# A change to a kernel

A Trainium2 kernel in raw Bass. Each change is traced through the code before it is run; then its result is given, and at the end why.

## The inputs

The reference program's inputs, by name, type and shape:

~~~text
x: float32 [50000, 64]
src: int32 [25000]
dst: int32 [25000]
edge_attr_2: float32 [25000, 2]
edge_attr_3: float32 [25000, 3]
L0_gnn_W1: float32 [25, 64, 64]
L0_gnn_root1: float32 [64, 64]
L0_gnn_bias1: float32 [64]
L0_gnn_W2: float32 [25, 64, 64]
L0_gnn_root2: float32 [64, 64]
L0_gnn_bias2: float32 [64]
L1_gnn_Wd1: float32 [3, 64]
L1_gnn_bd1: float32 [64]
L1_gnn_g1: float32 [64]
L1_gnn_b1: float32 [64]
L1_gnn_Wd2: float32 [64, 64]
L1_gnn_bd2: float32 [64]
L1_gnn_g2: float32 [64]
L1_gnn_b2: float32 [64]
L1_gnn_W1: float32 [64, 64]
L1_gnn_W2: float32 [64, 64]
L1_gnn_W3: float32 [64, 64]
~~~

## The kernel

This version passes the check below. Parts that the changes do not touch are left out, as marked.

~~~python
from contextlib import ExitStack
import concourse.bass as bass
from concourse import mybir
F32 = mybir.dt.float32
BF16 = mybir.dt.bfloat16
I32 = mybir.dt.int32
ALU = mybir.AluOpType
ACT = mybir.ActivationFunctionType
AX = mybir.AxisListType.X
P = 128
C = 64
K = 5
TPG = 4
EG = TPG * P
# ... lines 15 to 21 left out
SLOTS = 4
# ... lines 23 to 26 left out
class Group:
# ... lines 28 to 40 left out
    def slot(self, slots):
        return self.off % slots
# ... lines 43 to 48 left out
    def within(self, n, first=0):
        return self.h is not None or first <= self.off < n
# ... lines 51 to 58 left out
def wait(eng, steps, g, name=None):
    value = steps.at(g, name)
    if not isinstance(value, int) or value > 0:
        eng.wait_ge(steps.sem, value)
def wait_fill(eng, sems, g, per):
    value = g.uses(per, len(sems))
    if not isinstance(value, int) or value > 0:
        eng.wait_ge(sems[g.slot(len(sems))], value)
def build(nc, a, out):
    E = a["src"].shape[0]
    N = a["x"].shape[0]
    EGROUPS = -(-E // EG)
    NGROUPS = -(-N // NG)
    assert EGROUPS == NGROUPS and EGROUPS % 2 == 1
    G = EGROUPS
# ... lines 74 to 82 left out
    with ExitStack() as ctx:
# ... lines 84 to 91 left out
        def signals(prefix, names):
            return {n: steps(f"{prefix}_{n}", n) for n in names.split()}
# ... lines 94 to 106 left out
        Wd1 = sb("Wd1blocks", [4 * MT, MT, C])
        Wd2 = sb("Wd2blocks", [P, 2, C])
        bd2 = sb("bd2r", [P, 1, C])
        mcol = {n: sb(f"{n}c", [P, 1]) for n in ("g1", "b1", "g2", "b2")}
        wsum = sb("wsum", [P, 2, MT])
        spread = sb("spread", [P, 2, P])
        centre = sb("centre", [P, P])
        means = sb("means", [P, P])
        eps_col = sb("eps_col", [P, 1])
        Wqk = sb("Wqk", [P, 2, C])
        Wv = sb("Wv", [P, 2, C])
        srcI = sb("srcI", [P, TILES], I32)
        dstI = sb("dstI", [P, TILES], I32)
        thirdI = sb("thirdI", [P, TILES], I32)
        rowI = sb("rowI", [P, TILES], I32)
        idxI = sb("idxI", [P, TILES], I32)
        outI = sb("outI", [P, TILES], I32)
        A01 = sb("A01", [P, 2, TILES, K])
        A0, A1 = A01[:, 0], A01[:, 1]
        E3x = sb("E3x", [P, MG * MT, 4])
        DT = sb("DT", [P, MG * MT // 2, P])
        ends_cut = [sb(f"ends_cut{i}", [C, EG], BF16) for i in (0, 1)]
        begins_cut = [sb(f"begins_cut{i}", [P, EG + 2], BF16) for i in range(SLOTS)]
        arena = sb("arena", [P, ARENA])
        class Arena:
            def __init__(self, start=0):
                self.at = start
            def take(self, shape, dt=F32):
                n = 1
                for d in shape[1:]:
                    n *= d
                words = n // 2 if dt == BF16 else n
                v = arena[0:shape[0], self.at:self.at + words]
                self.at += words
                assert self.at <= ARENA
                if dt != F32:
                    v = v.bitcast(dt)
                if len(shape) == 2:
                    return v
                if len(shape) == 3:
                    return v.rearrange("p (a b) -> p a b", a=shape[1])
                return v.rearrange("p (a b c) -> p a b c", a=shape[1], b=shape[2])
        first = Arena()
        rows_i = first.take([P, 4, 2 * P], I32)
        rows_f = first.take([P, 4, 2 * P])
        rows_r = first.take([P, 2, 2 * P], BF16)
        ends_r = first.take([P, 2 * P])
        begins_r = first.take([P, 2 * P])
        ea2 = first.take([P, 2, P * 2])
        ea3 = first.take([P, 2, P * 3])
        vcol = sb("vcol", [P, 2, TILES])
        knots = sb("knots", [P, K + 1])
        mc = DT.rearrange("p t e -> p (t e)").rearrange("p (t c) -> p t c", c=C)
        mst = sb("mst", [P, 3, MG * MT])
        e3s = [sb(f"e3s{i}", [P, MT * 4]) for i in (0, 1)]
        gath = [sb(f"gath{i}", [P, TPG, 2, ROW]) for i in range(SLOTS)]
        gidx = [sb(f"gidx{i}", [P, 2 * TPG], I32) for i in range(SLOTS)]
        sidx = [sb(f"sidx{i}", [P, TPG], I32) for i in (0, 1)]
        srow = [sb(f"srow{i}", [P, TPG, U]) for i in (0, 1)]
        lnc = sb("lnc", [P, 2 * TPG, C])
        lnq = sb("lnq", [P, 2 * TPG, C])
        a0r = sb("a0r", [P, TPG, K])
        jst = sb("jst", [P, 5, TPG + NPP])
        msg = sb("msg", [P, TPG, C])
        nhT = sb("nhT", [P, 4 * P])
        nst = sb("nst", [P, 4, NPP])
        conv_mem = Arena()
        nx = [conv_mem.take([P, NPP, U]) for _ in (0, 1)]
        nt = [conv_mem.take([P, NPP, ROW]) for _ in (0, 1)]
        no = [conv_mem.take([P, NPP, U]) for _ in (0, 1)]
        nln, nq, nh = (conv_mem.take([P, NPP, C]) for _ in range(3))
        mlp_mem = Arena(conv_mem.at)
        V = conv_mem.take([P, TPG, K * C])
        ZT = [conv_mem.take([P, KC, P]) for _ in (0, 1)]
        Z = [conv_mem.take([P, TPG, KC * P]) for _ in (0, 1)]
        agg = [conv_mem.take([C, EG]) for _ in (0, 1)]
        ehT = conv_mem.take([P, 4 * P])
        be = [conv_mem.take([P, TPG, 2 * C]) for _ in (0, 1)]
        mx = [mlp_mem.take([P, MT * C]) for _ in (0, 1)]
        mg = [mlp_mem.take([P, MT * C]) for _ in (0, 1)]
# ... lines 187 to 193 stand in the diff
        XR, rstd = (att_mem.take([P, EG]) for _ in (0, 1))
        pp, d0, rise = (att_mem.take([P, EG]) for _ in range(3))
        held = [att_mem.take([P, EG + 1]) for _ in (0, 1)]
        sums = [att_mem.take([P, EG]) for _ in (0, 1)]
        rec = att_mem.take([P, TPG, C])
        XT = [att_mem.take([P, EG]) for _ in (0, 1)]
        mx3 = [att_mem.take([P, MT * C]) for _ in (0, 1)]
        squares = lnq.rearrange("p t c -> p (t c)")
        turns = []
        for b, width in ((0, P), (1, ROWS1)):
            cols = slice(b * P, b * P + width)
            for q, t in ((0, srcI), (1, dstI), (2, outI), (3, thirdI)):
                turns.append((rows_f[:, q, b * P:b * P + P], t[:, cols]))
            for c in (0, 1):
                turns.append((ea2[:, b, :].rearrange("t (p c) -> t c p", c=2)[:, c], vcol[:, c, cols]))
            for c in (0, 1, 2):
                turns.append((ea3[:, b, :].rearrange("t (p c) -> t c p", c=3)[:, c], E3x[:, cols, c]))
        PREP = 10
        COLS = len(turns)
        ROW_LOADS = 16 * 19
        MLP_WEIGHTS = 16 * (2 + 1 + 2 * len(mcol))
        WEIGHTS = 16 * (2 * (K + 3) + 6)
        bank = [ctx.enter_context(nc.psum_tensor(f"bank{i}", [P, 512], F32)) for i in range(8)]
        s_mem = sem("memsets")
        s_rows = sem("rows_loaded")
        s_w1 = sem("Wd1_loaded")
        s_mw = sem("mlp_weights_loaded")
        s_w = sem("weights_loaded")
        s_id = sem("ident_built")
        s_prep = sem("rows_prepared")
        s_tr = sem("rows_turned")
        s_col = sem("columns_stored")
        s_hat = sem("hats_made")
        s_neg = sem("W2_negated")
        s_wc = sem("weights_centred")
        s_rst = sem("restarts_written")
        s_zero, s_m0 = sem("T1_zeroed"), sem("M2_first_row_zeroed")
        s_iota, s_cm = sem("row_numbers_made"), sem("centring_made")
        pool_gate, pe_gate, sp_gate = sem("pool_gate"), sem("pe_gate"), sem("sp_gate")
        block = ctx.enter_context(nc.Block())
        def each(eng, step, before, after, n=G, ahead=2, first=0):
            middle = first + 3
            rounds = max(0, (n - ahead - middle) // UNROLL)
            for g in range(first - before, middle):
                step(Group(None, g))
            if rounds:
                with eng.Fori(0, rounds) as h:
                    for g in range(middle, middle + UNROLL):
                        step(Group(h, g))
            for g in range(middle + UNROLL * rounds, n + after):
                step(Group(None, g))
        def tiles_of(t, g):
            return t[:, bass.ds(g.times(TPG), TPG)]
        def back_tiles_of(t, g):
            return t[:, bass.ds(g.from_end(G, TPG), TPG)]
        def half_of(g):
            return slice(g.parity * TPG, g.parity * TPG + TPG)
        m1 = signals("mlp1", "copy turn turned product square keep var")
        m2 = signals("mlp2", "norm turn gelu product keep square var")
        m3 = signals("mlp3", "norm turn gelu")
        s_mvar, s_mroot = sem("mlp_variances"), sem("mlp_roots")
        def end_of(eng, steps_, n=G):
            eng.wait_ge(steps_.sem, n * len(steps_.names))
        def conv_sems(n):
            s = {
                "nload": pair(f"c{n}_nload"), "nstore": pair(f"c{n}_nstore"), "cut": pair(f"c{n}_cut"),
                "z": steps(f"c{n}_z", "z0 z1 z2 z3"), "turn": steps(f"c{n}_turn", "t0 t1 t2 t3"), "prod": steps(f"c{n}_prod", "m0 m1 m2 m3"),
                "zt": steps(f"c{n}_zt", "zt0 zt1 zt2 zt3"), "comb": steps(f"c{n}_comb", "v0 v1 v2 v3 pair quad msg"),
                "npe": steps(f"c{n}_npe", "nt nr"), "out": steps(f"c{n}_out", "out" if n == 1 else "acc out"),
                **signals(f"c{n}", "mt agg at row xn nts"),
            }
            if n == 1:
                s.update(signals("c1", "gidx sidx rowid esum ecen esq evar nsum ncen nsq nvar root a0r"))
                s["gathered"], s["scattered"] = pair("c1_gathered"), pair("c1_scattered")
                s["xstore"] = pair("c1_xstore")
                s["norm"] = steps("c1_norm", "mean eps rstd")
            else:
                s.update(signals("c2", "h idx et ets er"))
                s["gathered"] = [sem(f"c2_gathered_{i}") for i in range(SLOTS)]
                s["gidx"] = steps("c2_gidx", "src dst")
                s["base"] = steps("c2_base", "acc out")
                s["mstore"], s["tstore"], s["bstore"] = pair("c2_mstore"), pair("c2_tstore"), pair("c2_bstore")
            return s
        cs = {1: conv_sems(1), 2: conv_sems(2)}
        at = {
            "gathered": [sem(f"a_gathered_{i}") for i in range(SLOTS)], "scattered": pair("a_scattered"),
            "x1": steps("a_x1", "src dst"), "rstd": steps("a_rstd", "ln exp"),
            "bload": pair("a_bload"), "rload": pair("a_rload"), "cut": [sem(f"a_cut_{i}") for i in range(SLOTS)],
            "q": steps("a_q", "q1 q2"),
            "s1": steps("a_s1", "carry max rise"), "exp": steps("a_exp", "fall p gain d0"),
            "s2": steps("a_s2", "pv scan"), "fin": steps("a_fin", "rec y out"),
            **signals("a", "gidx sidx xt xr ce sq var xts rt full ft"),
# ... lines 286 to 293 left out
        def _(sp):
# ... lines 295 to 332 left out
            def load_ends(s, n):
                wait(sp, s["agg"], n - 2)
                sp.sem_inc(sp_gate, 1)
                sp.dma_start(ends_cut[n.parity][:, :],
                             ends_d[bass.ds(n.from_end(G, EG), EG)].rearrange("(a e) -> a e", a=1).broadcast_to([C, EG]))\
# ... lines 338 to 342 left out
            def step1(g):
                if (g + 2).within(G):
# ... lines 345 to 349 left out
                    rows, p = node_rows(a["x"], n)
                    sp.dma_start(nx[n.parity][0:p, :, 0:C], rows).then_inc(s["nload"][n.parity], 16)
                if (g + 1).within(G):
# ... lines 353 to 356 left out
                    rows, p = node_rows(T1n, n)
                    sp.dma_start(rows[:, :, 2 * U:ROW], nx[n.parity][0:p]).then_inc(s["xstore"][n.parity], 16)
                if g.within(G):
                    wait(sp, s["out"], g, "out")
                    sp.sem_inc(sp_gate, 1)
                    rows, p = node_rows(T1n, g)
                    sp.dma_start(rows[:, :, U:2 * U], no[g.parity][0:p]).then_inc(s["nstore"][g.parity], 16)
# ... lines 364 to 368 left out
            def step2(g):
                if (g - 2).within(G):
# ... lines 371 to 373 left out
                    sp.dma_start(M2[bass.ds(n.from_end(G, EG, 1), EG)].rearrange("(t p) c -> p t c", p=P),
                                 srow[n.parity][:, :, 0:C]).then_inc(t["mstore"][n.parity], 16)
                if (g - 1).within(G):
# ... lines 377 to 379 left out
                    rows, p = node_rows(out, n)
                    sp.dma_start(rows, no[n.parity][0:p, :, 0:C]).then_inc(t["nstore"][n.parity], 16)
                if (g + 1).within(G):
# ... lines 383 to 387 left out
                    rows, p = node_rows(T1n, n)
                    sp.dma_start(nt[n.parity][0:p], rows).then_inc(t["nload"][n.parity], 16)
                if (g - 1).within(G):
# ... lines 391 to 393 left out
                    sp.dma_start(MT2[:, bass.ds(n.from_end(G, EG), EG)], agg[n.parity]).then_inc(t["tstore"][n.parity], 16)
                if (g + 1).within(G):
                    load_ends(t, g + 1)
                if g.within(G):
                    wait(sp, t["base"], g, "out")
                    sp.sem_inc(sp_gate, 1)
                    sp.dma_start(B2[bass.ds(g.from_end(G, EG), EG)].rearrange("(t p) c -> p t c", p=P),
# ... lines 401 to 404 left out
            def step3(g):
                if (g + 2).within(G):
                    n = g + 2
                    wait(sp, at["full"], n - 2)
                    sp.sem_inc(sp_gate, 1)
                    sp.dma_start(runs[n.parity][:, :], MT2[:, bass.ds(n.times(EG), EG)]).then_inc(at["rload"][n.parity], 16)
                    wait(sp, at["s1"], n - SLOTS, "max")
                    sp.sem_inc(sp_gate, 1)
                    sp.dma_start(begins_cut[n.slot(SLOTS)][:, :],
                                 begins_d[bass.ds(n.times(EG), EG + 2)].rearrange("(a e) -> a e", a=1).broadcast_to([P, EG + 2]))\
                        .then_inc(at["cut"][n.slot(SLOTS)], 16)
                if (g + 1).within(G):
                    n = g + 1
                    wait(sp, at["x1"], n - 2, "dst")
                    sp.sem_inc(sp_gate, 1)
                    sp.dma_start(b2[n.parity], B2[bass.ds(n.times(EG), EG)].rearrange("(t p) c -> p t c", p=P))\
# ... lines 421 to 423 left out
        def _(pool):
# ... lines 425 to 447 left out
            def gather(slot, table, k, width, done):
                for j in range(TPG):
                    pool.indirect_dma_start(
                        out=gath[slot][:, j, k, 0:width], out_offset=None, in_=table,
                        in_offset=bass.IndirectOffsetOnAxis(gidx[slot][:, k * TPG + j:k * TPG + j + 1], 0),
                    ).then_inc(done[slot], 16)
# ... lines 454 to 482 left out
            def step(g):
                n = g + 3
                if n.within(G):
                    wait(pool, t["gidx"], n, "dst")
                    wait(pool, t["base"], n - SLOTS, "acc")
                    wait(pool, t["idx"], n - SLOTS)
                    pool.sem_inc(pool_gate, 1)
                    gather(n.slot(SLOTS), T1n, 0, ROW, t["gathered"])
                    gather(n.slot(SLOTS), T1n, 1, ROW, t["gathered"])
# ... lines 492 to 495 left out
            def step(g):
                if (g + 3).within(G):
                    n = g + 3
                    wait(pool, at["gidx"], n)
                    wait(pool, at["x1"], n - SLOTS, "src")
                    pool.sem_inc(pool_gate, 1)
                    gather(n.slot(SLOTS), M2, 0, C, at["gathered"])
                if (g - 1).within(G):
                    n = g - 1
                    wait(pool, at["sidx"], n)
                    wait(pool, at["fin"], n, "out")
# ... lines 507 to 511 left out
        def _(act):
# ... lines 513 to 527 left out
            def gidx2(g):
                wait_fill(act, cs[2]["gathered"], g - SLOTS, 32 * TPG)
                for k, t in ((0, srcI), (1, dstI)):
                    act.activation(gidx[g.slot(SLOTS)][:, k * TPG:(k + 1) * TPG], back_tiles_of(t, g), ACT.Copy)\
# ... lines 532 to 584 left out
            def conv(n):
                s = cs[n]
                def step(g):
# ... lines 588 to 593 left out
                    if n == 2 and (g + 3).within(G, SLOTS):
# ... lines 595 to 608 left out
                    if n == 2 and g.within(G):
                        wait_fill(act, s["gathered"], g, 32 * TPG)
                        act.activation(back_tiles_of(idxI, g), gath[g.slot(SLOTS)][:, :, 0, C], ACT.Copy)\
# ... lines 612 to 651 left out
            for g in range(SLOTS):
# ... lines 653 to 655 left out
            def copy_gidx(g):
                wait_fill(act, at["gathered"], g - SLOTS, 16 * TPG)
                act.activation(gidx[g.slot(SLOTS)][:, 0:TPG], tiles_of(idxI, g), ACT.Copy).then_inc(at["gidx"].sem, 1)
            for i in range(SLOTS):
                wait_fill(act, cs[2]["gathered"], Group(None, G - SLOTS + i), 32 * TPG)
            end_of(act, cs[2]["idx"])
            for g in range(SLOTS):
# ... lines 663 to 672 left out
            def step(g):
# ... lines 674 to 682 left out
                if (g + 3).within(G, SLOTS):
# ... lines 684 to 707 left out
        def _(pe):
            pe.wait_ge(s_id, 2)
            pe.wait_ge(s_prep, PREP)
            for n, (v, _) in enumerate(turns):
# ... lines 712 to 800 left out
                        mm = pe.matmul(bank[7][:, q * P:q * P + P], nhT[:, q * P:q * P + P], root[n - 1][:, :],
                                       start=True, stop=True)
                    mm.then_inc(s["npe"].sem, 1)
                def turn_ends(g):
                    wait(pe, s["h"], g)
                    wait(pe, s["nts"], g - 1)
                    pe.sem_inc(pe_gate, 1)
                    for j in range(TPG):
                        tr = pe.transpose(bank[6][:, j * P:j * P + P],
                                          (lnc, lnq)[g.parity][:, 2 * j:2 * j + 2, :].rearrange("p t c -> p (t c)"), ident[:, :])
                    tr.then_inc(s["et"].sem, 1)
                def end_roots(g):
                    wait(pe, s["ets"], g)
                    wait(pe, s["out"], g - 1, "acc")
                    for j in range(TPG):
                        mm = pe.matmul(bank[7][:, j * P:j * P + P], ehT[:, j * P:j * P + P], root[1][:, :],
                                       start=True, stop=True)
                    mm.then_inc(s["er"].sem, 1)
                def turn_back(e):
                    wait(pe, s["agg"], e)
                    wait(pe, s["row"], e - 1)
                    pe.sem_inc(pe_gate, 1)
                    for j in range(TPG):
                        tr = pe.transpose(bank[5][:, j * C:j * C + C], agg[e.parity][:, j * P:j * P + P],
                                          ident[0:C, 0:C])
                    tr.then_inc(s["at"].sem, 1)
                def step(g):
                    if g.within(G):
                        product(g, 0)
                        if n == 2:
                            turn_ends(g)
                    if (g - 1).within(G):
                        turn_messages(g - 1)
                    if g.within(G):
                        turn_z(g, 2)
                        product(g, 1)
                        if n == 1:
                            turn_nodes(g)
                        else:
                            end_roots(g)
                        turn_z(g, 3)
                        product(g, 2)
                        if n == 2:
                            turn_nodes(g)
                    if (g + 1).within(G):
                        turn_z(g + 1, 0)
                    if g.within(G):
                        if n == 1:
                            node_roots(g)
                        product(g, 3)
                        if n == 2:
                            node_roots(g)
                    if (g + 1).within(G):
                        turn_z(g + 1, 1)
                    if (g - 1).within(G):
                        turn_back(g - 1)
                each(pe, step, 1, 1)
            pe.wait_ge(s_w, WEIGHTS)
            pe.wait_ge(s_neg, 1)
            pe.wait_ge(s_cm, 4)
            conv(1)
            layer2(*LAYER2[1])
            conv(2)
            each(pe, lambda g: turn_chunk(g, m3, mx3), 0, 0, MG)
            end_of(pe, m3["gelu"], MG)
            def offsets(e, b, reader, name):
                wait(pe, at[reader], e - 2, name)
                pairs = DT[:, bass.ds(e.times(TPG // 2), TPG // 2), :]
                for j in (0, 1):
                    pe.matmul(bank[b + e.parity].rearrange("p (t h e) -> p h t e", h=2, e=P)[:, j],
                              spread[:, j, :], pairs, start=(j == 0), stop=False, skip_group_check=True)
            def step(g):
                if g.within(G):
                    wait(pe, at["xts"], g)
                    for b, W in ((2, Wqk), (4, Wv)):
                        pe.matmul(bank[b + g.parity][:, :], W[:, :, :].rearrange("p t c -> p (t c)"),
                                  XT[g.parity][:, :], start=False, stop=True, skip_group_check=True)\
                            .then_inc(at["q"].sem, 1)
                if (g + 1).within(G):
                    e = g + 1
# ... lines 881 to 887 stand in the diff
                    offsets(e, 2, "s1", "rise")
                    wait(pe, at["xr"], e)
                    pe.matmul(bank[0][:, :], centre[:, :], XR[:, :], start=True, stop=True).then_inc(at["ce"].sem, 1)
                    offsets(e, 4, "s2", "pv")
                    wait(pe, at["sq"], e)
                    wait(pe, at["rstd"], e - 1, "ln")
                    pe.sem_inc(pe_gate, 1)
                    pe.matmul(bank[7][:, :], means[:, :], squares, start=True, stop=True).then_inc(at["var"].sem, 1)
                if (g + 2).within(G):
                    e = g + 2
                    wait(pe, at["full"], e)
                    wait(pe, at["x1"], e - 1, "dst")
                    pe.sem_inc(pe_gate, 1)
                    for j in range(TPG):
                        tr = pe.transpose(bank[1][:, j * C:j * C + C], full[e.parity][:, j * P:j * P + P],
                                          ident[0:C, 0:C])
                    tr.then_inc(at["ft"].sem, 1)
                if g.within(G):
                    wait(pe, at["s2"], g, "scan")
                    wait(pe, at["fin"], g - 1, "y")
                    pe.sem_inc(pe_gate, 1)
                    for j in range(TPG):
                        tr = pe.transpose(bank[6][:, j * P:j * P + P], sums[g.parity][:, j * P:j * P + P],
                                          ident[:, :])
                    tr.then_inc(at["rt"].sem, 1)
            each(pe, step, 2, 0)
        @block.vector
        def _(dve):
            V_ = nc.vector
            V_.memset(pad16[:, :], 0.0)
            V_.memset(srow[0][:, :, C:U], 0.0)
            V_.memset(srow[1][:, :, C:U], 0.0)
            V_.memset(rows_i[:, 0], 0).then_inc(s_mem, 1)
            V_.memset(rows_i[:, 1], int(SKIP)).then_inc(s_mem, 1)
            V_.memset(rows_i[:, 2:4], -1).then_inc(s_mem, 1)
            V_.memset(ea2[:, :, :], 0.0).then_inc(s_mem, 1)
            V_.memset(ea3[:, :, :], 0.0).then_inc(s_mem, 1)
            for t in (Wk[0][C:P, KC - 1], Wk[1][C:P, KC - 1], root[0][:, :], root[1][:, :],
                      Wd1[:, :, :], Wd2[:, :, :], Wv[:, :, :], spread[:, :, :]):
                V_.memset(t, 0.0)
            for k in range(K):
                V_.memset(knots[:, k:k + 1], -float(k))
            V_.memset(knots[:, K:K + 1], 1.0)
            V_.memset(E3x[:, :, :], 1.0).then_inc(s_mem, 1)
            V_.memset(zero[:, :], 0.0).then_inc(s_mem, 1)
            n = 0
            def prep(ins):
                nonlocal n
                ins.then_inc(s_prep, 1)
                n += 1
            dve.wait_ge(s_rows, ROW_LOADS)
            dve.wait_ge(s_mem, 7)
            prep(V_.tensor_copy(rows_f[:, 0], rows_i[:, 0]))
            prep(V_.tensor_scalar(rows_f[:, 1], rows_i[:, 1], float(N - 1), None, ALU.min))
            prep(V_.tensor_tensor(begins_r, rows_i[:, 1], rows_i[:, 2], ALU.not_equal))
            dve.wait_ge(s_prep, n)
            prep(V_.tensor_scalar(rows_r[:, 0], begins_r, RESTART, None, ALU.mult))
            prep(V_.tensor_tensor(ends_r, rows_i[:, 1], rows_i[:, 3], ALU.is_equal))
            dve.wait_ge(s_prep, n)
            prep(V_.tensor_scalar(rows_r[:, 1], ends_r, -RESTART, RESTART, ALU.mult, ALU.add))
            prep(V_.scalar_tensor_tensor(out=rows_f[:, 2], in0=ends_r, scalar=SKIP, in1=rows_i[:, 1],
                                         op0=ALU.mult, op1=ALU.add))
            prep(V_.scalar_tensor_tensor(out=rows_f[:, 3], in0=begins_r, scalar=-SKIP, in1=rows_i[:, 1],
                                         op0=ALU.mult, op1=ALU.add))
            dve.wait_ge(s_prep, n)
            prep(V_.tensor_scalar(rows_f[:, 3], rows_f[:, 3], SKIP, None, ALU.add))
            dve.wait_ge(s_prep, n)
            prep(V_.tensor_scalar(rows_f[:, 3], rows_f[:, 3], 3.0, None, ALU.mult))
            assert n == PREP
            for k, (_, dest) in enumerate(turns):
                dve.wait_ge(s_tr, k + 1)
                width = dest.shape[1]
                V_.tensor_copy(dest, bank[k % 8][:, 0:width]).then_inc(s_col, 1)
            dve.wait_ge(s_col, len(turns))
            dve.wait_ge(s_w1, 16 * 2 * MT)
            def centre_weights(n, w, p, b):
                total, mean = wsum[0:p, 0, 0:b], wsum[0:p, 1, 0:b]
                if n:
                    dve.wait_ge(s_wc, 3 * n)
                V_.tensor_reduce(total, w[:, :, :], AX, ALU.add).then_inc(s_wc, 1)
# ... lines 968 to 970 left out
                V_.tensor_tensor(w[:, :, :], w[:, :, :], mean.unsqueeze(2).broadcast_to([p, b, C]), ALU.add)\
# ... lines 972 to 977 left out
            def var(g, s):
                wait(dve, s["square"], g)
                V_.tensor_reduce(mst[:, 0, bass.ds(g.times(MT), MT)], mq[g.parity][:, :, :], AX, ALU.add)\
                    .then_inc(s["var"].sem, 1)
            def roots(s, n):
                end_of(dve, s["var"], MG)
                V_.tensor_scalar(mst[:, 1, :], mst[:, 0, :], 1.0 / C, EPS, ALU.mult, ALU.add).then_inc(s_mvar, 1)
                dve.wait_ge(s_mroot, n)
                V_.reciprocal(mst[:, 1, :], mst[:, 2, :]).then_inc(s_mem, 1)
# ... lines 987 to 1029 left out
            def layer2(first, last):
                def step(g):
                    if (g + 2).within(last, first):
                        norm(g + 2, m2, mx)
                    if g.within(last, first):
                        wait(dve, m2["product"], g)
                        V_.tensor_tensor(chunk_of(mc, g), as_chunk(bank[2 + g.parity][:, :]),
                                         bd2[:, :, :].broadcast_to([P, MT, C]), ALU.add).then_inc(m2["keep"].sem, 1)
# ... lines 1038 to 1041 left out
            def conv(n):
# ... lines 1043 to 1050 left out
                def sum_ends(g):
# ... lines 1052 to 1054 left out
                    rows = gath[g.slot(SLOTS)].rearrange("p t e c -> p (t e) c")
                    V_.tensor_tensor((lnc, lnq)[g.parity][:, :, :], rows[:, :, 0:C], rows[:, :, U:U + C], ALU.add)\
# ... lines 1057 to 1073 left out
                def scan(g):
# ... lines 1075 to 1080 left out
                    V_.tensor_tensor_scan(agg[g.parity][:, ::-1], ends_cut[g.parity][:, ::-1],
                                          bank[4][0:C, ::-1], agg[1 - g.parity][:, 0:1], ALU.add, ALU.max)\
# ... lines 1083 to 1090 left out
                def add_pairs(g):
                    wait(dve, s["comb"], g, "v3")
                    V_.tensor_tensor(V[:, :, 0:2 * C], V[:, :, 0:2 * C], V[:, :, 2 * C:4 * C], ALU.add)\
                        .then_inc(s["comb"].sem, 1)
                def add_quads(g):
                    wait(dve, s["comb"], g, "pair")
                    V_.tensor_tensor(V[:, :, 0:C], V[:, :, 0:C], V[:, :, C:2 * C], ALU.add)\
                        .then_inc(s["comb"].sem, 1)
                def add_last(g):
                    wait(dve, s["comb"], g, "quad")
                    wait(dve, s["mt"], g - 1)
                    V_.tensor_tensor(msg[:, :, :], V[:, :, 0:C], V[:, :, 4 * C:5 * C], ALU.add)\
                        .then_inc(s["comb"].sem, 1)
                def node_in(g):
# ... lines 1105 to 1110 left out
                    else:
                        wait_fill(dve, s["nload"], g, 16)
                        wait(dve, s["npe"], g - 1, "nt")
                        V_.tensor_tensor(nh[:, :, :], nt[g.parity][:, :, 0:C], nt[g.parity][:, :, U:U + C], ALU.add)\
                            .then_inc(s["xn"].sem, 1)
                def node_out(g):
# ... lines 1117 to 1120 left out
                    if n == 2:
                        V_.tensor_tensor(o, r, nt[g.parity][:, :, 2 * U:2 * U + C], ALU.add).then_inc(s["out"].sem, 1)
                        wait(dve, s["out"], g, "acc")
                        r = o
                    V_.tensor_tensor(o, r, bias[n - 1][:, :].unsqueeze(1).broadcast_to([P, NPP, C]), ALU.add)\
                        .then_inc(s["out"].sem, 1)
                def base_out(g):
# ... lines 1128 to 1131 left out
                    rows = gath[g.slot(SLOTS)].rearrange("p t e c -> p (t e) c")
                    V_.tensor_tensor(o, r, rows[:, :, 2 * U:2 * U + C], ALU.add).then_inc(s["base"].sem, 1)
                    wait(dve, s["base"], g, "acc")
                    V_.tensor_tensor(o, o, bias[1][:, :].unsqueeze(1).broadcast_to([P, NPP, C]), ALU.add)\
                        .then_inc(s["base"].sem, 1)
                def sums(g):
                    wait(dve, s["norm"], g - 1, "eps")
                    if g.within(G):
                        wait_fill(dve, s["gathered"], g, 16 * TPG)
                        V_.tensor_reduce(jsum[:, 0:TPG], gath[g.parity][:, :, 0, 0:C], AX, ALU.add)\
                            .then_inc(s["esum"].sem, 1)
                    if (g - 1).within(G):
                        wait_fill(dve, s["nload"], g - 1, 16)
                        V_.tensor_reduce(jsum[:, TPG:], nx[1 - g.parity][:, :, 0:C], AX, ALU.add)\
# ... lines 1146 to 1154 left out
                def centre_rows(g):
                    wait(dve, s["norm"], g, "mean")
                    if g.within(G):
                        wait(dve, s["z"], g - 2, "z3")
                        V_.tensor_tensor(lnc[:, half_of(g), :], gath[g.parity][:, :, 0, 0:C],
                                         jmean[:, 0:TPG].unsqueeze(2).broadcast_to([P, TPG, C]), ALU.add)\
                            .then_inc(s["ecen"].sem, 1)
                    if (g - 1).within(G):
                        wait(dve, s["xn"], g - 2)
                        V_.tensor_tensor(nln[:, :, :], nx[1 - g.parity][:, :, 0:C],
                                         jmean[:, TPG:].unsqueeze(2).broadcast_to([P, NPP, C]), ALU.add)\
                            .then_inc(s["ncen"].sem, 1)
                def variances(g):
                    if g.within(G):
                        wait(dve, s["esq"], g)
                        V_.tensor_reduce(jsum[:, 0:TPG], lnq[:, 0:TPG, :], AX, ALU.add).then_inc(s["evar"].sem, 1)
                    if (g - 1).within(G):
                        wait(dve, s["nsq"], g - 1)
                        V_.tensor_reduce(jsum[:, TPG:], nq[:, :, :], AX, ALU.add).then_inc(s["nvar"].sem, 1)
                def plus_eps(g):
                    if g.within(G):
                        wait(dve, s["evar"], g)
                    if (g - 1).within(G):
                        wait(dve, s["nvar"], g - 1)
                    V_.tensor_scalar(jv, jsum, 1.0 / C, EPS, ALU.mult, ALU.add).then_inc(s["norm"].sem, 1)
                def step(g):
                    now, ahead = g.within(G), (g + 1).within(G)
                    e = g + 2
                    stats = n == 1 and (e.within(G) or ahead)
                    def roots():
                        if stats:
                            wait(dve, s["root"], e)
                            V_.reciprocal(jy, jt).then_inc(s["norm"].sem, 1)
                    if now and n == 1:
                        node_in(g)
                    if ahead and n == 1:
                        scaled(g + 1)
                    if now:
                        weigh(g, 0)
                    if ahead and n == 2:
                        sum_ends(g + 1)
                    if stats:
                        sums(e)
                    if ahead:
                        spread_z(g + 1, 0)
                    if stats:
                        mean(e)
                    if ahead:
                        spread_z(g + 1, 1)
                    if stats:
                        centre_rows(e)
                    if now:
                        weigh(g, 1)
                        if n == 2:
                            node_in(g)
                    if (g - 1).within(G):
                        scan(g - 1)
                    if now and n == 2:
                        base_out(g)
                    if stats:
                        variances(e)
                    if ahead:
                        spread_z(g + 1, 2)
                    if stats:
                        plus_eps(e)
                    if now:
                        weigh(g, 2)
                    if ahead:
                        spread_z(g + 1, 3)
                    if now:
                        weigh(g, 3)
                    roots()
                    if now:
                        add_pairs(g)
                        add_quads(g)
                        add_last(g)
                        node_out(g)
                each(dve, step, 2, 1)
            dve.wait_ge(s_w, WEIGHTS)
            dve.wait_ge(s_hat, 2 * K)
            conv(1)
            end_of(dve, cs[1]["comb"])
            layer2(*LAYER2[1])
            end_of(dve, m2["var"], MG)
            conv(2)
            roots(m2, 2)
            each(dve, lambda g: norm(g, m3, mx3), 0, 0, MG)
            V_.memset(held[1][:, EG:EG + 1], RESTART).then_inc(s_mem, 1)
            V_.memset(full[1][:, EG - 1:EG], 0.0).then_inc(s_mem, 1)
            V_.memset(sums[1][:, EG - 1:EG], 0.0).then_inc(s_mem, 1)
            dve.wait_ge(s_mem, 14)
            s1, s2, fin = at["s1"], at["s2"], at["fin"]
            def hold_full(g):
                wait_fill(dve, at["rload"], g, 16)
                wait_fill(dve, at["cut"], g, 16)
                wait(dve, at["ft"], g - 2)
                wait(dve, at["full"], g - 1)
                V_.tensor_tensor_scan(full[g.parity][:, :], begins_cut[g.slot(SLOTS)][0:C, 0:EG], runs[g.parity][:, :],
                                      full[1 - g.parity][:, EG - 1:EG], ALU.add, ALU.max).then_inc(at["full"].sem, 1)
# ... lines 1254 to 1261 stand in the diff
                V_.tensor_tensor(X[:, :, 0, :], bank[1][:, 0:TPG * C].rearrange("p (t c) -> p t c", c=C),
                                 b2[g.parity][:, :, C:2 * C], ALU.add).then_inc(at["x1"].sem, 1)
            def normalise(g):
                wait(dve, at["rstd"], g, "exp")
                wait(dve, at["q"], g - 2, "q2")
                V_.scalar_tensor_tensor(out=XT[g.parity][:, :], in0=bank[0][:, :], scalar=0.0, in1=rstd[:, :],
                                        op0=ALU.max, op1=ALU.mult).then_inc(at["xts"].sem, 1)
            def next_cut(g):
                return begins_cut[g.slot(SLOTS)][:, 1:EG + 1]
            def running_max(g):
                now, before = held[g.parity], held[1 - g.parity]
                wait(dve, s1, g - 1, "rise")
                V_.tensor_copy(now[:, 0:1], before[:, EG:EG + 1]).then_inc(s1.sem, 1)
                wait(dve, s1, g, "carry")
                wait(dve, at["q"], g, "q1")
                V_.tensor_tensor_scan(now[:, 1:EG + 1], bank[2 + g.parity][:, :], next_cut(g), now[:, 0:1],
                                      ALU.max, ALU.add).then_inc(s1.sem, 1)
            def above_held(g):
                wait(dve, s1, g, "max")
                wait(dve, at["exp"], g - 1, "gain")
                V_.tensor_tensor(rise[:, :], bank[2 + g.parity][:, :], held[g.parity][:, 0:EG], ALU.subtract)\
                    .then_inc(s1.sem, 1)
            def weigh_values(g):
                wait(dve, at["exp"], g, "p")
                wait(dve, at["q"], g, "q2")
                V_.tensor_tensor(pp[C:P, :], pp[C:P, :], bank[4 + g.parity][C:P, :], ALU.mult).then_inc(s2.sem, 1)
            def running_sums(g):
                wait(dve, s2, g, "pv")
                wait(dve, at["exp"], g, "d0")
                wait(dve, at["rt"], g - 2)
                V_.tensor_tensor_scan(sums[g.parity][:, :], d0[:, :], pp[:, :], sums[1 - g.parity][:, EG - 1:EG],
                                      ALU.mult, ALU.add).then_inc(s2.sem, 1)
            output = bank[6][:, :].rearrange("p (t h c) -> p t h c", h=2, c=C)
            def reciprocal(g):
                wait(dve, at["rt"], g)
                wait(dve, fin, g - 1, "out")
                V_.reciprocal(rec[:, :, :], output[:, :, 0, :]).then_inc(fin.sem, 1)
            def finish(g):
                wait(dve, fin, g, "rec")
                V_.tensor_tensor(rec[:, :, :], rec[:, :, :], output[:, :, 1, :], ALU.mult).then_inc(fin.sem, 1)
# ... lines 1302 to 1326 stand in the diff
        "L0_gnn_root2", "L0_gnn_bias2", "L1_gnn_Wd1", "L1_gnn_bd1", "L1_gnn_g1", "L1_gnn_b1", "L1_gnn_Wd2",
        "L1_gnn_bd2", "L1_gnn_g2", "L1_gnn_b2", "L1_gnn_W1", "L1_gnn_W2", "L1_gnn_W3"]
def kernel(**inputs):
    import numpy as _np
    import concourse.bacc as _bacc
    from concourse import mybir as _mybir
    from concourse.bass_utils import run_bass_kernel_spmd as _run
    nc = _bacc.Bacc("TRN2", target_bir_lowering=False, num_devices=1)
    arrays, args = {}, {}
    for name in _INS:
        v = _np.ascontiguousarray(inputs[name])
        arrays[f"in_{name}_dram"] = v
        args[name] = nc.dram_tensor(f"in_{name}_dram", v.shape, _mybir.dt.from_np(v.dtype), kind="ExternalInput").ap()
    shape = arrays["in_x_dram"].shape
    out = nc.dram_tensor("out_0_dram", shape, _mybir.dt.float32, kind="ExternalOutput").ap()
    build(nc, args, out)
    r = _run(nc, [arrays], core_ids=[0])
    return r.results[0]["out_0_dram"]
~~~

## The check

Each version is built for the chip and then run in the instruction-level simulator with its race detector on. The run must end, and the outputs must be finite and agree with the reference within bounds. A version can fail by a data race, a semaphore race, a deadlock, NaN or inf, wrong values, a read of memory that it has not written, or a refusal by the build. The simulator fills memory that was never written with NaN and refuses most reads of bytes that still belong to an earlier tile.

## Change 1, to the kernel above

~~~diff
--- before.py
+++ after.py
@@ -187,7 +187,7 @@
         mq = [lnc, lnq]
         e3T = [nhT[0:4 * MT, i * P:i * P + P] for i in (0, 1)]
         att_mem = Arena()
-        x1 = [att_mem.take([P, 2 * TPG, C]) for _ in (0, 1)]
+        x1 = [att_mem.take([P, 2 * TPG, C]) for _ in range(SLOTS)]
         b2 = [att_mem.take([P, TPG, 2 * C]) for _ in (0, 1)]
         runs = [att_mem.take([C, EG]) for _ in (0, 1)]
         full = [att_mem.take([C, EG]) for _ in (0, 1)]
@@ -881,7 +881,7 @@
                     wait(pe, at["x1"], e, "dst")
                     wait(pe, at["xts"], e - 1)
                     pe.sem_inc(pe_gate, 1)
-                    rows = x1[e.parity].rearrange("p (t e) c -> p t (e c)", e=2)
+                    rows = x1[e.slot(SLOTS)].rearrange("p (t e) c -> p t (e c)", e=2)
                     for j in range(TPG):
                         tr = pe.transpose(bank[0][:, j * P:j * P + P], rows[:, j], ident[:, :])
                     tr.then_inc(at["xt"].sem, 1)
@@ -1254,8 +1254,8 @@
             def x1_ends(g):
                 wait_fill(dve, at["gathered"], g, 16 * TPG)
                 wait_fill(dve, at["bload"], g, 16)
-                X = x1[g.parity].rearrange("p (t e) c -> p t e c", e=2)
-                wait(dve, fin, g - 2, "out")
+                X = x1[g.slot(SLOTS)].rearrange("p (t e) c -> p t e c", e=2)
+                wait(dve, fin, g - SLOTS, "out")
                 V_.tensor_tensor(X[:, :, 1, :], gath[g.slot(SLOTS)][:, :, 0, 0:C], b2[g.parity][:, :, 0:C], ALU.add)\
                     .then_inc(at["x1"].sem, 1)
                 wait(dve, at["ft"], g)
@@ -1302,25 +1302,26 @@
                 wait(dve, fin, g, "y")
                 wait_fill(dve, at["scattered"], g - 2, 16 * TPG)
                 V_.tensor_tensor(srow[g.parity][:, :, 0:C], rec[:, :, :],
-                                 x1[g.parity].rearrange("p (t e) c -> p t e c", e=2)[:, :, 0, :], ALU.add)\
+                                 x1[g.slot(SLOTS)].rearrange("p (t e) c -> p t e c", e=2)[:, :, 0, :], ALU.add)\
                     .then_inc(fin.sem, 1)
             def step(g):
                 now = g.within(G)
-                if (g - 1).within(G):
-                    reciprocal(g - 1)
                 if now:
                     normalise(g)
-                if (g - 1).within(G):
-                    finish(g - 1)
                 if (g + 1).within(G):
                     x1_ends(g + 1)
                 if now:
                     running_max(g)
                     above_held(g)
+                if (g - 1).within(G):
+                    reciprocal(g - 1)
+                if now:
+                    weigh_values(g)
+                if (g - 1).within(G):
+                    finish(g - 1)
                 if (g + 2).within(G):
                     hold_full(g + 2)
                 if now:
-                    weigh_values(g)
                     running_sums(g)
             each(dve, step, 2, 1)
 _INS = ["x", "src", "dst", "edge_attr_2", "edge_attr_3", "L0_gnn_W1", "L0_gnn_root1", "L0_gnn_bias1", "L0_gnn_W2",
~~~

### Trace

1. Hunks in order.
 - `x1` grows from 2 to `SLOTS` = 4 buffers in `att_mem`, so `b2`, `runs`, `full` and all later attention views move up.
 - The PE transpose into `bank[0]` reads `x1[e.slot(SLOTS)]`.
 - `x1_ends` writes that slot, and its wait becomes `fin` of g - 4, "out".
 - The last add of `finish` reads the slot view.
 - In DVE `step`, `reciprocal(g-1)` moves after `above_held(g)`, `finish(g-1)` moves after `weigh_values(g)`, and `weigh_values(g)` now precedes `hold_full(g+2)`.

2. Space. Each `x1` takes 8*64 = 512 words, so growth is 1024 words (4 KiB) inside the arena. `bank` chunks of 512 with C = 64 imply MT = 8. The attention total is now 2048+1024+1024+1024+1024+1536+1026+1024+256+1024+1024 = 12034 words, formerly 11010. The test is `assert self.at <= ARENA`. `ARENA` is in left-out lines, so no limit can be formed. This remains an open risk, not a finding.

3. Do the moved views hit live conv data? Taking U as about 65, conv places `agg` near 8488-9512, `ehT` to 10024 and `be` to 11048.
 - The memset of `held[1]`'s last column now hits word 8705. The old `sums[1]` memset hit that same word, with no DVE wait between the two memsets, so the ordering is the same as for the old write.
 - `sums[1]` now hits 9729, in `ehT`. PE read that before `er`, ahead of the base output of conv 2.
 - `full[1]` hits 5119, in `ZT`, whose product reads precede the `comb` steps.
 - `mx3` moves to 11010-12034 and overlaps `be` less than before.
 - `XT` now covers `be`. Its first write follows a `bload` of B2, which must follow the B2 stores. The SP transition lines are left out.
 No printed conflict appears.

4. Is each slot written before it is read? `x1_ends(0)` at step -1 writes slot 0, then group 1 slot 1, 2 slot 2, 3 slot 3. PE does `wait(pe, at["x1"], e, "dst")` before reading the slot of e. `finish(e)` reads the same slot. A middle trip, g = 7: `x1_ends(8)` writes slot 0, last used by group 4. It waits for `fin` of 4, "out", finished in DVE step 5. PE's transpose of group 4 lies behind that result through `q`, the scans and `rt`. `finish(6)` reads slot 2, untouched until `x1_ends(10)`. Loop slots use `g.off % slots`, the same rule as `gath[g.slot(SLOTS)]` in the same loop. The new lag closes this.

5. Would the old lag of two have been too short? In step g, `x1_ends(g+1)` now runs before `finish(g-1)`. With parity it would wait for an "out" later in its own queue. The lag is now g + 1 - 4 = g - 3, so that cycle does not exist.

6. Can `reciprocal(g-1)` block? It needs `rt(g-1)`, the end of PE step g-1, which needs the scan of g-1 and `fin` "y" of g-2. Both were issued in DVE step g-1. PE then issues q(g), which `running_max(g)` needs and for which `normalise(g)` has supplied `xts`.

7. Can `weigh_values(g)` before `hold_full(g+2)` lock? It needs `exp` "p" of g and q2 of g. PE step g issues xt, ce and var of g+1 before it waits for `full` of g+2. Their DVE inputs are x1(g+1), `xts` of g, `rise` of g-1 and "pv" of g-1, all earlier. ScalarE can therefore finish its g+1 statistics even if they precede "p"; its exact order is left out. `hold_full(g+2)` needs `ft(g)`, from PE step g-2. PE's wait for `full(g+2)` is met by DVE without needing `rt(g)`. No cycle.

8. Do `bank[6]` and `rec` survive? PE writes `rt(g)` after the scan of g and `wait(pe, at["fin"], g - 1, "y")`. DVE issues both `reciprocal(g-1)` and the multiply before `running_sums(g)`. `reciprocal` also waits for the prior "out" before rewriting `rec`. `weigh_values` between them touches only `pp` and bank 4/5. The `fin` order stays rec, y, out.

9. Ends. At g = -2 only `hold_full(0)` runs, at -1 `x1_ends(0)` and `hold_full(1)`; `fin` values for negative groups are non-positive and skipped. At g = 0 no reciprocal runs. At g = G only `reciprocal(G-1)` and `finish(G-1)` run, with `rt(G-1)` from PE's last step. `scattered` of g-3 comes from Pool step g-2, whose gather of g+1 waits on x1 "src" of g-3. That closes as well.

10. Same-engine hazards: the Trainium skill's VectorE page says DRAIN does not make a read-after-write safe. "rec", "y", "pv", "carry" and "max" each keep their explicit waits, so the reorder exposes no such pair. The riskiest new access is the DVE write of `x1[(g+1)%4]` ahead of `finish(g-1)`, closed by `wait(dve, fin, g - SLOTS, "out")`. The forecast is a pass, with the unseen `ARENA` limit as the main doubt.

Verdict before the run: it passes the check (chance of passing: 73 in 100).

### Result

The version failed with a data race.

~~~text
RaceCondition: Single-core race (core 0)
WRITE(arena) without proper synchronization with prior op READ(arena) that updates c2_nstore_odd to 384, but this WRITE only waited on c2_nstore_odd >= 368. The prior op is SDMA packets on HWDGE queue of SP (qSPDynamicHW) engines 0,1,2,3,4,5,6,7,8,9,10,11,12,13,14,15 (#508 on engine 0).
Prior Instruction I-691 :  SP DMACopy out=[dt.float32@out_0_dram_set+3080192:[[64, 1024], [1, 1], [1, 64]]] in=[dt.float32@arena_set+4896:[[15200, 128], [68, 8], [1, 64]]] queue=qSPDynamicHW mode=Copy oob_is_err=True cce_op=AluOpType.bypass single_packet=False ant_dge_precooked=False  update:S[c2_nstore_odd]+=16
Current Instruction I-8352 : DVE Memset out=[dt.float32@arena_set+5119:[[15200, 64], [1, 1]]] mode=Const constant=0  update:S[memsets]++1
  F
~~~

## Trying a fix

The prior read is SP's store of `no[1]` to `out`: it starts at arena word 4896 and spans eight rows of stride 68, up to 5440. DVE had waited for `c2_nstore_odd` 368, one store short of 384. The current write, word 5119 on 64 partitions, is the memset of `full[1][:, EG-1:EG]`. Formerly `full[1]` ended at 1024+1024+1024+1024 = 4096 words, so the memset hit 4095, below `no[1]`. Four `x1` buffers of 512 words push that to 5119, and no printed wait on the last store precedes it. The `range(SLOTS)` allocation set this off. A repair must keep the memset off `no[1]` or wait for the store. Placing buffers 2 and 3 after `mx3` also restores every other attention view's address; a wait would cover only the stores.

~~~diff
--- before.py
+++ after.py
@@ -188,5 +188,5 @@
         e3T = [nhT[0:4 * MT, i * P:i * P + P] for i in (0, 1)]
         att_mem = Arena()
-        x1 = [att_mem.take([P, 2 * TPG, C]) for _ in range(SLOTS)]
+        x1 = [att_mem.take([P, 2 * TPG, C]) for _ in (0, 1)]
         b2 = [att_mem.take([P, TPG, 2 * C]) for _ in (0, 1)]
         runs = [att_mem.take([C, EG]) for _ in (0, 1)]
@@ -199,4 +199,5 @@
         XT = [att_mem.take([P, EG]) for _ in (0, 1)]
         mx3 = [att_mem.take([P, MT * C]) for _ in (0, 1)]
+        x1 += [att_mem.take([P, 2 * TPG, C]) for _ in range(SLOTS - 2)]
         squares = lnq.rearrange("p t c -> p (t c)")
         turns = []
~~~

The memset returns to word 4095, and all older attention views regain the addresses that passed before. Only `x1[2]` and `x1[3]` are new, at words 11010 to 12034; the total stays below the row size of 15200 in the message. They overlie conv's `Z`, but are first written for groups 2 and 3, long after conv 2's products. The remaining doubt is the reordered DVE step against left-out ScalarE lines, which the first message may have hidden. Chance of passing: 88 in 100.

The patched version passed the check.

The run confirms that moving `x1[2]` and `x1[3]` behind `mx3`, which takes the memset off `no[1]`, cures the race and that the reordered DVE steps pass the check; the patched version was not run on a chip. It adds no wait and keeps all four buffers and the new order. What it gives up is one contiguous `x1` block. No wait orders the early memset after the last stores; it is safe because its word again lies in `nt[1]`. A later growth ahead of `full` that moved it into `no[0]` or `no[1]` would need a wait for that buffer's last store.

## Why change 1 failed

The rule comes from the code and the message: reuse by an engine's write needs the store's completion. The Trainium skill's DMA page gives only the full semaphore count as proof of completion. Before the change the memset fell in `nt[1]`, whose fills DVE had waited for and which DVE itself read.

A chip has the same unordered pair; if the store reads late, it emits a zero at row 3, column 19. Whether it would be that late is not run.

The trace in hindsight. Step 3 went wrong: "`full[1]` hits 5119, in `ZT`, whose product reads precede the `comb` steps." Its layout amounts to `NPP` = 4. The printed `base_out` adds a gather view of 2*TPG = 8 rows to an operand shared with a `[P, NPP, C]` broadcast, so `NPP` is 8. Column `C` of a gathered row is read, and `rows[:, :, 2 * U:ROW]` receives a `U`-wide tile, so `ROW` is 3U. Even with the trace's U of 65, `no[1]` spans 4680..5199 and contains 5119. The question left to ask was which wait covers the last odd store.

Other placements for the failing version were false too: word 9729 lies in `Z[0]`, not `ehT`; `agg` starts at 12096; `XT` (9986..11009) and `mx3` (11010..12033) overlap `Z`, not `be`. Word 8705 was correctly computed and lies in `ZT[1]`. Step 2's total of 12034 is right and holds for the patched version as well; the message's partition step of 15200 words settles its doubt.

To carry over. When a buffer in an overlaid arena grows, recompute both layouts from printed shapes and, for each early write into a moved view, find the old tenant and what orders the write after its last accesses, by engines and by DMA. Waits for slot reuse inside the earlier loop do not cover its last stores.
